# Pass A on the tensor engine: bookkeeping of PSUM bank semaphores for skipped stages, and accumulation flags of the attention output

A Trainium2 kernel in raw Bass, reviewed for correctness before it was run.

## The reference

~~~python
import numpy as np
import jax
import jax.numpy as jnp
def _softmax(x, axis=-1):
    return jax.nn.softmax(x, axis=axis)
def _gelu(x):
    return jax.nn.gelu(x, approximate=True)
def _silu(x):
    return jax.nn.silu(x)
def _sigmoid(x):
    return jax.nn.sigmoid(x)
def _layernorm(x, axis=-1, eps=1e-05):
    m = jnp.mean(x, axis=axis, keepdims=True)
    v = jnp.var(x, axis=axis, keepdims=True)
    return (x - m) / jnp.sqrt(v + eps)
def _scatter_add(tgt, idx, src, axis=0):
    return tgt.at[idx].add(src)
def _segment_sum(src, seg, n):
    return jax.ops.segment_sum(src, seg, n)
kernel_name = 'mk_recurrent_d1_jaxref_r4_78e0d2'
def setup_inputs(seed: int=0):
    np.random.seed(seed)
    _w = jnp.asarray
    def _L0_attn_setup():
        import jax, jax.numpy as jnp
        import numpy as np
        EMBED = 512
        HEADS = 16
        HEAD_DIM = EMBED // HEADS
        CHUNK = 128
        BASE = 10000.0
        EPS = 1e-06
        def _alibi_log_decay(h):
            slopes = 2.0 ** (-8.0 * (jnp.arange(h, dtype=jnp.float32) + 1.0) / h)
            return -slopes
        def _lrpe_rotate(x):
            b, n, h, d = x.shape
            half = d // 2
            theta = BASE ** (-2.0 * jnp.arange(half, dtype=jnp.float32) / d)
            ang = jnp.arange(n, dtype=jnp.float32)[:, None] * theta[None, :]
            cos = jnp.cos(ang)[None, :, None, :]
            sin = jnp.sin(ang)[None, :, None, :]
            x1, x2 = (x[..., :half], x[..., half:])
            return jnp.concatenate([x1 * cos - x2 * sin, x1 * sin + x2 * cos], axis=-1)
        def _lightning_attn(q, k, v, log_lam):
            b, n, h, d = q.shape
            C = CHUNK
            nc = n // C
            qc = q.reshape(b, nc, C, h, d).transpose(1, 0, 2, 3, 4)
            kc = k.reshape(b, nc, C, h, d).transpose(1, 0, 2, 3, 4)
            vc = v.reshape(b, nc, C, h, d).transpose(1, 0, 2, 3, 4)
            i = jnp.arange(C, dtype=jnp.float32)
            diff = i[:, None] - i[None, :]
            D = jnp.where(diff[None] >= 0, jnp.exp(log_lam[:, None, None] * diff[None]), 0.0)
            decay_q = jnp.exp(log_lam[None, :] * (i[:, None] + 1.0))
            decay_k = jnp.exp(log_lam[None, :] * (C - 1.0 - i[:, None]))
            lam_C = jnp.exp(log_lam * C)
            def step(S, qkv):
                qi, ki, vi = qkv
                scores = jnp.einsum('bthd,bshd->bhts', qi, ki) * D[None]
                o_intra = jnp.einsum('bhts,bshd->bthd', scores, vi)
                o_inter = jnp.einsum('bthd,bhde->bthe', qi * decay_q[None, :, :, None], S)
                S_new = lam_C[None, :, None, None] * S + jnp.einsum('bshd,bshe->bhde', ki * decay_k[None, :, :, None], vi)
                return (S_new, o_intra + o_inter)
            S0 = jnp.zeros((b, h, d, d), q.dtype)
            _, o = jax.lax.scan(step, S0, (qc, kc, vc))
            return o.transpose(1, 0, 2, 3, 4).reshape(b, n, h, d)
        def _gated_group_rmsnorm(o, gate, weight):
            b, n, d = o.shape
            x = o * jax.nn.sigmoid(gate)
            xg = x.reshape(b, n, HEADS, HEAD_DIM)
            ms = jnp.mean(xg * xg, axis=-1, keepdims=True)
            xg = xg * jax.lax.rsqrt(ms + EPS)
            return xg.reshape(b, n, d) * weight
        key = jax.random.key(seed)
        ks = jax.random.split(key, 8)
        b, n, d = (2, 512, EMBED)
        std = 0.02
        return {'x': jax.random.normal(ks[0], (b, n, d), jnp.float32), 'Wq': jax.random.normal(ks[1], (d, d), jnp.float32) * std, 'Wk': jax.random.normal(ks[2], (d, d), jnp.float32) * std, 'Wv': jax.random.normal(ks[3], (d, d), jnp.float32) * std, 'Wo': jax.random.normal(ks[4], (d, d), jnp.float32) * std, 'Wg1': jax.random.normal(ks[5], (d, HEAD_DIM), jnp.float32) * std, 'Wg2': jax.random.normal(ks[6], (HEAD_DIM, d), jnp.float32) * std, 'norm_weight': jnp.ones((d,), jnp.float32)}
    _L0_attn_in = _L0_attn_setup()
    def _L0_ffn_setup():
        import jax, jax.numpy as jnp
        import numpy as np
        B, S, D = (1, 512, 512)
        F = 128
        E = 16
        K = 4
        def _swiglu(x, wg, wu, wd):
            return jax.nn.silu(x @ wg) * (x @ wu) @ wd
        key = jax.random.key(seed)
        ks = jax.random.split(key, 10)
        s = 0.02
        return {'hidden_states': jax.random.normal(ks[0], (B, S, D), dtype=jnp.float32), 'gate_w': jax.random.normal(ks[1], (E, D), dtype=jnp.float32) * s, 'Wg': jax.random.normal(ks[2], (E, D, F), dtype=jnp.float32) * s, 'Wu': jax.random.normal(ks[3], (E, D, F), dtype=jnp.float32) * s, 'Wd': jax.random.normal(ks[4], (E, F, D), dtype=jnp.float32) * s, 'sWg': jax.random.normal(ks[5], (D, F), dtype=jnp.float32) * s, 'sWu': jax.random.normal(ks[6], (D, F), dtype=jnp.float32) * s, 'sWd': jax.random.normal(ks[7], (F, D), dtype=jnp.float32) * s, 'shared_gate_w': jax.random.normal(ks[8], (D, 1), dtype=jnp.float32) * s}
    _L0_ffn_in = _L0_ffn_setup()
    _d = {'L0_attn_x': _L0_attn_in['x'], 'L0_attn_Wq': _L0_attn_in['Wq'], 'L0_attn_Wk': _L0_attn_in['Wk'], 'L0_attn_Wv': _L0_attn_in['Wv'], 'L0_attn_Wo': _L0_attn_in['Wo'], 'L0_attn_Wg1': _L0_attn_in['Wg1'], 'L0_attn_Wg2': _L0_attn_in['Wg2'], 'L0_attn_norm_weight': _L0_attn_in['norm_weight'], 'L0_ffn_gate_w': _L0_ffn_in['gate_w'], 'L0_ffn_Wg': _L0_ffn_in['Wg'], 'L0_ffn_Wu': _L0_ffn_in['Wu'], 'L0_ffn_Wd': _L0_ffn_in['Wd'], 'L0_ffn_sWg': _L0_ffn_in['sWg'], 'L0_ffn_sWu': _L0_ffn_in['sWu'], 'L0_ffn_sWd': _L0_ffn_in['sWd'], 'L0_ffn_shared_gate_w': _L0_ffn_in['shared_gate_w']}
    _x0 = _d['L0_attn_x']
    _d['L0_attn_x'] = jax.random.normal(jax.random.fold_in(jax.random.key(seed), 1), (8, 512, 512), dtype=_x0.dtype)
    del _x0
    return _d
def reference(L0_attn_x, L0_attn_Wq, L0_attn_Wk, L0_attn_Wv, L0_attn_Wo, L0_attn_Wg1, L0_attn_Wg2, L0_attn_norm_weight, L0_ffn_gate_w, L0_ffn_Wg, L0_ffn_Wu, L0_ffn_Wd, L0_ffn_sWg, L0_ffn_sWu, L0_ffn_sWd, L0_ffn_shared_gate_w):
    def _L0_attn_ref(x, Wq, Wk, Wv, Wo, Wg1, Wg2, norm_weight):
        import jax, jax.numpy as jnp
        import numpy as np
        EMBED = 512
        HEADS = 16
        HEAD_DIM = EMBED // HEADS
        CHUNK = 128
        BASE = 10000.0
        EPS = 1e-06
        def _alibi_log_decay(h):
            slopes = 2.0 ** (-8.0 * (jnp.arange(h, dtype=jnp.float32) + 1.0) / h)
            return -slopes
        def _lrpe_rotate(x):
            b, n, h, d = x.shape
            half = d // 2
            theta = BASE ** (-2.0 * jnp.arange(half, dtype=jnp.float32) / d)
            ang = jnp.arange(n, dtype=jnp.float32)[:, None] * theta[None, :]
            cos = jnp.cos(ang)[None, :, None, :]
            sin = jnp.sin(ang)[None, :, None, :]
            x1, x2 = (x[..., :half], x[..., half:])
            return jnp.concatenate([x1 * cos - x2 * sin, x1 * sin + x2 * cos], axis=-1)
        def _lightning_attn(q, k, v, log_lam):
            b, n, h, d = q.shape
            C = CHUNK
            nc = n // C
            qc = q.reshape(b, nc, C, h, d).transpose(1, 0, 2, 3, 4)
            kc = k.reshape(b, nc, C, h, d).transpose(1, 0, 2, 3, 4)
            vc = v.reshape(b, nc, C, h, d).transpose(1, 0, 2, 3, 4)
            i = jnp.arange(C, dtype=jnp.float32)
            diff = i[:, None] - i[None, :]
            D = jnp.where(diff[None] >= 0, jnp.exp(log_lam[:, None, None] * diff[None]), 0.0)
            decay_q = jnp.exp(log_lam[None, :] * (i[:, None] + 1.0))
            decay_k = jnp.exp(log_lam[None, :] * (C - 1.0 - i[:, None]))
            lam_C = jnp.exp(log_lam * C)
            def step(S, qkv):
                qi, ki, vi = qkv
                scores = jnp.einsum('bthd,bshd->bhts', qi, ki) * D[None]
                o_intra = jnp.einsum('bhts,bshd->bthd', scores, vi)
                o_inter = jnp.einsum('bthd,bhde->bthe', qi * decay_q[None, :, :, None], S)
                S_new = lam_C[None, :, None, None] * S + jnp.einsum('bshd,bshe->bhde', ki * decay_k[None, :, :, None], vi)
                return (S_new, o_intra + o_inter)
            S0 = jnp.zeros((b, h, d, d), q.dtype)
            _, o = jax.lax.scan(step, S0, (qc, kc, vc))
            return o.transpose(1, 0, 2, 3, 4).reshape(b, n, h, d)
        def _gated_group_rmsnorm(o, gate, weight):
            b, n, d = o.shape
            x = o * jax.nn.sigmoid(gate)
            xg = x.reshape(b, n, HEADS, HEAD_DIM)
            ms = jnp.mean(xg * xg, axis=-1, keepdims=True)
            xg = xg * jax.lax.rsqrt(ms + EPS)
            return xg.reshape(b, n, d) * weight
        b, n, d = x.shape
        q = (x @ Wq).reshape(b, n, HEADS, HEAD_DIM)
        k = (x @ Wk).reshape(b, n, HEADS, HEAD_DIM)
        v = (x @ Wv).reshape(b, n, HEADS, HEAD_DIM)
        q = jax.nn.silu(q)
        k = jax.nn.silu(k)
        q = _lrpe_rotate(q)
        k = _lrpe_rotate(k)
        log_lam = _alibi_log_decay(HEADS)
        o = _lightning_attn(q, k, v, log_lam).reshape(b, n, d)
        gate = x @ Wg1 @ Wg2
        o = _gated_group_rmsnorm(o, gate, norm_weight)
        return o @ Wo
    def _L0_ffn_ref(hidden_states, gate_w, Wg, Wu, Wd, sWg, sWu, sWd, shared_gate_w):
        import jax, jax.numpy as jnp
        import numpy as np
        B, S, D = (1, 512, 512)
        F = 128
        E = 16
        K = 4
        def _swiglu(x, wg, wu, wd):
            return jax.nn.silu(x @ wg) * (x @ wu) @ wd
        bsz, seq_len, dim = hidden_states.shape
        flat = hidden_states.reshape(-1, dim)
        T = flat.shape[0]
        router_logits = flat @ gate_w.T
        router_probs = jax.nn.softmax(router_logits.astype(jnp.float32), axis=-1)
        routing_weights, selected_experts = jax.lax.top_k(router_probs, K)
        routing_weights = routing_weights / routing_weights.sum(axis=-1, keepdims=True)
        routing_weights = routing_weights.astype(hidden_states.dtype)
        comb = jnp.sum(jax.nn.one_hot(selected_experts, E, dtype=flat.dtype) * routing_weights[..., None], axis=1)
        mixed = jnp.zeros_like(flat)
        for e in range(E):
            out_e = _swiglu(flat, Wg[e], Wu[e], Wd[e])
            mixed = mixed + comb[:, e:e + 1] * out_e
        shared = _swiglu(flat, sWg, sWu, sWd)
        shared_gate = jax.nn.sigmoid(flat @ shared_gate_w)
        return (mixed + shared * shared_gate).reshape(bsz, seq_len, dim)
    x = L0_attn_x
    xn = _layernorm(x, axis=-1)
    s = _L0_attn_ref(xn, L0_attn_Wq, L0_attn_Wk, L0_attn_Wv, L0_attn_Wo, L0_attn_Wg1, L0_attn_Wg2, L0_attn_norm_weight)
    g = _silu(_L0_ffn_ref(xn, L0_ffn_gate_w, L0_ffn_Wg, L0_ffn_Wu, L0_ffn_Wd, L0_ffn_sWg, L0_ffn_sWu, L0_ffn_sWd, L0_ffn_shared_gate_w))
    x = x + s * g
    return x
_drawn_inputs = setup_inputs
def setup_inputs(seed=0):
    import zlib
    import numpy as np
    out = dict(_drawn_inputs(seed))
    spreads = {'L0_attn_norm_weight': (1.0, 0.6)}
    factors = {'L0_attn_Wq': 8.0,
     'L0_attn_Wk': 8.0,
     'L0_attn_Wv': 8.0,
     'L0_attn_Wo': 8.0,
     'L0_attn_Wg1': 8.0,
     'L0_attn_Wg2': 8.0,
     'L0_ffn_gate_w': 8.0,
     'L0_ffn_Wg': 8.0,
     'L0_ffn_Wu': 8.0,
     'L0_ffn_Wd': 8.0,
     'L0_ffn_sWg': 8.0,
     'L0_ffn_sWu': 8.0,
     'L0_ffn_sWd': 8.0,
     'L0_ffn_shared_gate_w': 8.0}
    for name, (base, spread) in spreads.items():
        noise = np.random.default_rng([zlib.crc32(name.encode()), seed]).standard_normal(out[name].shape)
        drawn = base * np.exp(spread * noise) if base else spread * noise
        out[name] = jnp.asarray(drawn.astype(out[name].dtype))
    for name, factor in factors.items():
        out[name] = (out[name] * factor).astype(out[name].dtype)
    return out
~~~

## The kernel before

This version failed with a semaphore race:

~~~text
SemaphoreRace: PE (I-3511) increments semaphore 107:bank7_full from 13 to 14 and is not ordered after Activation (I-1284)'s wait for it >= 13, which can be met by PE (I-3488) (incremented it to 13) and also by this update: on hardware the wait may pass after either.
~~~

Parts that the change does not touch are left out, as marked.

~~~python
import concourse.bass as bass
from concourse import mybir
from contextlib import ExitStack
import numpy as np
F32 = mybir.dt.float32
F16 = mybir.dt.float16
I32 = mybir.dt.int32
ALU = mybir.AluOpType
ACT = mybir.ActivationFunctionType
AXX = mybir.AxisListType.X
ABSMAX = bass.bass_isa.ReduceOp.absmax
P = 128
NB, SEQ, DM = 8, 512, 512
NTOK = NB * SEQ
NT = NTOK // P
TPB = SEQ // P
DC = DM // P
NH, HD = 16, 32
HQ = P // HD
NG = NH // HQ
E, TOPK, FF = 16, 4, 128
NE = E + 1
REG = NTOK + P
CT = NTOK * TOPK // P + E
CTILES = CT + NT
ROWS = E * REG + NTOK + (CT - NTOK * TOPK // P) * P
WEXP = 2 * DC * 2 * FF + 2 * DM
GU = 2 * FF
XS = 256.0
LN_EPS, RMS_EPS = 1e-5, 1e-6
NKIND = 8
NROUTE = 47
NSMALL = 64
SWAP = [(i + HD // 2) % HD for i in range(HD)]
TAB = {}
# ... lines 36 to 40 left out
NTAB = _at
# ... lines 42 to 96 left out
def build(nc, x, wq, wk, wv, wo, w_small, wg2, norm_w, w_gate, w_up, w_down, tab_d, tab16_d, out):
    ctx = ExitStack()
    with ctx:
        def sb(name, shape, dt, where=ctx):
            return where.enter_context(nc.sbuf_tensor(name, shape, dt))
        def sem(name):
            return ctx.enter_context(nc.semaphore(name))
        xg = nc.dram_tensor("expert_rows", [ROWS, 2 * DM], F16, kind="Internal").ap()
        yg = nc.dram_tensor("expert_outputs", [CTILES * P, DM], F32, kind="Internal").ap()
        s_d = nc.dram_tensor("attention_out", [NTOK, DM], F32, kind="Internal").ap()
        bank = [ctx.enter_context(nc.psum_tensor(f"bank{i}", [P, 512], F32)) for i in range(8)]
# ... lines 108 to 228 left out
        LOOP = {}
        def lsem(name, n, rows=1):
            LOOP[name] = (sem(name), n, rows)
        USE, UPB = pass_a_banks()
# ... lines 233 to 253 left out
        def wait(eng, name, r, m):
            value = at(name, r, m)
            if not (isinstance(value, int) and value <= 0):
                eng.wait_ge(S(name), value)
        def apart(eng):
            eng.nop(nofuse=True)
        def full(stage):
            return S(f"bank{USE[stage][0]}_full")
        def filled(eng, r, *stage, row=0):
            i, k = USE[stage]
            wait(eng, f"bank{i}_full", (r[0], r[1] + row - ahead(stage)), k + 1)
        READER = {}
        for j in range(TPB):
# ... lines 267 to 283 left out
        BEFORE = {}
        for i in range(8):
            mine = sorted((s for s in USE if USE[s][0] == i), key=lambda s: USE[s][1])
            for n, s in enumerate(mine):
                BEFORE[s] = (mine[n - 1], -1 if n == 0 else 0)
        def emptied(eng, turn, *stage):
            before, row = BEFORE[stage]
            while isinstance(turn[0], int) and turn[0] == NB - 1 and row == 0 and ahead(before):
                before, row = BEFORE[before]
            name, m = READER[before]
            wait(eng, name, (turn[0], turn[1] + row + ahead(before)), m)
        scattered = sem("scattered")
        tab_in = sem("tab_in")
# ... lines 297 to 360 left out
        XH, XL, HT, GUB, YB = 0, 1, 2, 3, 5
        @block.sync
        def _(sp):
# ... lines 364 to 373 left out
            FIRST = (-1, 1)
# ... lines 375 to 377 left out
            sp.dma_start(nw[:, :], norm_w.rearrange("(c p) -> p c", p=P),
                         allow_slow_non_contiguous=True).then_inc(tab_in, 16)
            sp.dma_start(wg2_sb[HD:2 * HD, :], wg2).then_inc(tab_in, 16)
            for i, w in ((3, wo), (0, wq), (1, wk), (2, wv)):
# ... lines 382 to 395 left out
            for j in range(TPB):
                store_x(FIRST, j)
            def turn_of_a(b, last=False):
                row, following = (b, 0), (b, 1)
                wait(sp, "raw_max", row, 0)
# ... lines 401 to 446 left out
            sp.wait_ge(meta_ready, 2)
            def load_rows(t, k, first=False):
                row = sp.value_load(row_i[0:1, bass.ds(t, 1)], min_val=0, max_val=ROWS - P)
                if not first:
# ... lines 451 to 485 left out
        def _(pool):
# ... lines 487 to 527 left out
            pool.wait_ge(tab_in, 48)
            def turn_of_a(b, last=False):
                row, following = (b, 0), (b, 1)
                for u in range(2 * NG):
# ... lines 532 to 579 left out
        def _(act):
# ... lines 581 to 597 left out
            def small_read(r):
                filled(act, r, "small", 0)
                filled(act, r, "gate", NG - 1, row=-1)
                act.activation(gT[:, :], bank[USE["small", 0][0]][0:NSMALL, :], ACT.Copy,
                               scale=inv_x[0:NSMALL, 4:5]).then_inc(S("gT_ready"), 1)
            def exponents(r):
# ... lines 604 to 606 left out
            def silu_qk(r, u):
                filled(act, r, "qk", u)
                wait(act, "swap_done", r, u - 1)
                wait(act, "cos_done", r, u - 1)
                act.activation(qs[:, u % 2, :], bank[USE["qk", u][0]][:, :], ACT.Silu,
                               scale=ix(u // NG)).then_inc(S("qs_ready"), 1)
            def values(r, j):
                filled(act, r, "v", j)
                if j == 0:
                    filled(act, r, "o", TPB - 1, row=-1)
                    filled(act, r, "kv", TPB - 2, row=-1)
                act.activation(v_sb[:, j, :], bank[USE["v", j][0]][:, :], ACT.Copy,
                               scale=ix(2)).then_inc(S("v_ready"), 1)
            def gates(r, g):
                filled(act, r, "gate", g)
                wait(act, "og_ready", r, 0)
                act.activation(sig[:, g, :], bank[USE["gate", g][0]][:, :],
                               ACT.Sigmoid).then_inc(S("sig_ready"), 1)
            def squares(r, c):
                wait(act, "og_ready", r, c + 1)
                if c:
                    filled(act, r, "ms", c - 1)
                else:
                    filled(act, r, "ms", TPB - 1, row=-1)
                act.activation(sq[:, :], og[:, :], ACT.Square).then_inc(S("sq_ready"), 1)
            def roots(r, c):
                filled(act, r, "ms", c)
                wait(act, "rec_done", r, c)
                act.activation(std[:, :], bank[USE["ms", c][0]][:, :], ACT.Sqrt, bias=rms_eps[:, 0:1],
                               scale=1 / (HD * XS ** 2)).then_inc(S("std_ready"), 1)
            def high_o(r, c):
                wait(act, "on_ready", r, c + 1)
                if c:
                    filled(act, r, "wo", c - 1)
                else:
                    filled(act, r, "wo", TPB - 1, row=-1)
                act.activation(oT[:, 0, :, :].rearrange("p g n -> p (g n)"), on[:, :],
                               ACT.Copy).then_inc(S("ohi_ready"), 1)
            def finish(r, c):
                filled(act, r, "wo", c)
                wait(act, f"s_out{c % 2}", r, 16 * (c // 2))
                act.activation(s_sb[:, c % 2, :], bank[USE["wo", c][0]][:, :], ACT.Copy,
                               scale=ix(3)).then_inc(S("s_ready"), 1)
            high((-1, 1), 0)
# ... lines 651 to 669 left out
            silu_qk((-1, 1), 1)
            def turn_of_a(b, last=False):
                row, following = (b, 0), (b, 1)
                for u in range(2, 2 * NG):
# ... lines 674 to 679 left out
                for c in range(1, TPB):
                    if c == 3 and not last:
                        turn_high(following, 0)
                        high(following, 3)
# ... lines 684 to 688 left out
                    finish(row, c - 1)
                    if c == 1 and not last:
                        high(following, 0)
                        high(following, 1)
                    if c == 2 and not last:
                        high(following, 2)
                roots(row, TPB - 1)
# ... lines 696 to 703 left out
            with act.Fori(0, NB - 1) as b:
                turn_of_a(b)
            turn_of_a(NB - 1, last=True)
            barrier(act, a_done)
            act.wait_ge(csc_ready, 1)
# ... lines 709 to 722 left out
            def silu_gate(t, k):
                act.wait_ge(gu_done, t + 1)
                act.activation(sg[:, k % 2, :], bank[GUB + k % 2][:, 0:FF], ACT.Silu,
                               scale=inv_x[:, 5:6]).then_inc(sg_ready, 1)
            def h_high(t, k):
                act.wait_ge(h_ready, t + 1)
                act.activation(h16[:, k % 2, 0, :], hf[:, k % 2, :], ACT.Copy).then_inc(h_hi, 1)
            def y_read(t, k):
                act.wait_ge(y_done, t + 1)
                act.wait_ge(y_out[k], t * 4 + (16 - 4 * k))
                act.activation(y_sb[:, k, :], bank[YB + k % 2][:, :], ACT.Copy,
                               scale=csc[:, 1:2]).then_inc(y_ready, 1)
            def tiles_of(base, first=False, last=False):
                for k in range(4):
                    t = base + k
                    silu_gate(t, k)
                    if not (last and k == 3):
                        x_high(t + 1, (k + 1) % 4)
                    if not (first and k == 0):
                        y_read(t - 1, (k - 1) % 4)
                    h_high(t, k)
            x_high(0, 0)
            tiles_of(0, first=True)
            with act.Fori(1, NC4 - 1) as g:
                tiles_of(g * 4)
            tiles_of(CTILES - 4, last=True)
            y_read(CTILES - 1, 3)
            barrier(act, c_done)
# ... lines 751 to 757 left out
        def _(dve):
# ... lines 759 to 765 left out
            def moments(r, j):
# ... lines 767 to 770 left out
                wait(dve, "rstd_ready", r, j + 1 - TPB)
                apart(dve)
                dve.bn_aggr(mv[:, j, :], stats[:, j, :]).then_inc(S("mv_ready"), 1)
            def normalize(r, j):
# ... lines 775 to 779 left out
            def turn_low(r, j):
                filled(dve, r, "xl", j)
                if j == 0:
                    filled(dve, r, "v", TPB - 1, row=-1)
                dve.tensor_copy(xT[:, 1, :, j * P:(j + 1) * P],
                                half(USE["xl", j][0])[:, 0:DM].rearrange("p (c n) -> p c n", c=DC),
                                ).then_inc(S("xTl_ready"), 1)
            def logits(r):
                filled(dve, r, "rt", 0)
                wait(dve, "exp_ready", r, 0)
                dve.tensor_copy(lg[:, :, :], bank[USE["rt", 0][0]][:, 0:TPB * 32].rearrange(
                    "p (j n) -> p j n", j=TPB)[:, :, 0:E + 1]).then_inc(S("logits_ready"), 1)
                wait(dve, "logits_ready", r, 1)
# ... lines 793 to 816 left out
            dve.tensor_reduce(amax[:, 3:4], stage[:, 3, :], AXX, ALU.max,
                              apply_absolute_value=True).then_inc(amax_ready, 1)
            for i in range(3):
                dve.wait_ge(w_in[i], 16)
                dve.tensor_reduce(amax[:, i:i + 1], stage[:, i, :], AXX, ALU.max,
                                  apply_absolute_value=True).then_inc(amax_ready, 1)
            dve.wait_ge(small_in, 16)
            dve.tensor_reduce(amax[:, 4:5], raw_small[:, :], AXX, ALU.max,
                              apply_absolute_value=True).then_inc(amax_ready, 1)
            dve.wait_ge(last_in, 48)
            dve.tensor_reduce(amax[:, 5:8], raw_last[:, :, :], AXX, ALU.max,
                              apply_absolute_value=True).then_inc(amax_ready, 1)
            def powers(lo, hi, chain, n):
                k = slice(lo, hi)
# ... lines 831 to 856 left out
            logits((-1, 1))
            def turn_of_a(b, last=False):
                row, following = (b, 0), (b, 1)
                def rotate(u):
                    wait(dve, "qs_ready", row, u + 1)
                    apart(dve)
                    dve.stream_shuffle(qswap[:, :], qs[:, u % 2, :], SWAP).then_inc(S("swap_done"), 1)
                    wait(dve, "swap_done", row, u + 1)
# ... lines 865 to 881 left out
                wait(dve, "exp_ready", row, 2)
                apart(dve)
                for j in range(TPB):
                    step(dve.max(m8[:, j, :], pp[:, j, 0:E]))
# ... lines 886 to 890 left out
                settle()
                apart(dve)
                for j in range(TPB):
                    step(dve.match_replace(marked[:, j, :], msel[:, j, :], pp[:, j, :], -2.0))
# ... lines 895 to 906 left out
                filled(dve, row, "rank", 0)
                ranks = bank[USE["rank", 0][0]][:, 0:2 * TPB * E].rearrange("p (a j n) -> p a j n", a=2, j=TPB)
                for j in range(TPB):
                    step(dve.tensor_tensor(count[:, j + 1, :], count[:, j, :], ranks[:, 1, j, :], ALU.add))
# ... lines 911 to 919 left out
                settle()
                apart(dve)
                for j in range(TPB):
                    step(dve.max(k8[:, j, :], key[:, j, :]))
# ... lines 924 to 939 left out
                def decayed_keys(c):
                    filled(dve, row, "kt", c)
                    filled(dve, row, "kv", (c - 1) % (TPB - 1), row=-1 if c == 0 else 0)
                    dve.tensor_tensor(kd[:, :], bank[USE["kt", c][0]][:, :], T("dk"),
                                      ALU.mult).then_inc(S("kd_ready"), 1)
                def masked(c, h):
                    filled(dve, row, "sc", c, h)
                    if h == 0:
                        filled(dve, row, "o", (c - 1) % TPB, row=-1 if c == 0 else 0)
                    dve.tensor_tensor(probs[:, h, :], bank[USE["sc", c, h][0]][:, :],
                                      T("mask")[:, h * NG * P:(h + 1) * NG * P],
                                      ALU.mult).then_inc(S("probs_ready"), 1)
                def gated(c):
# ... lines 953 to 957 left out
                    dve.tensor_tensor(og[:, :].rearrange("p (g n) -> p g n", g=NG),
                                      bank[USE["o", c][0]][:, :].rearrange("p (g n) -> p g n", g=NG),
                                      sig[:, :, c * P:(c + 1) * P], ALU.mult).then_inc(S("og_ready"), 1)
                def new_state(c):
                    filled(dve, row, "kv", c)
                    dve.tensor_tensor(state_in[:, :], bank[USE["kv", c][0]][:, :], T("bd"),
                                      ALU.mult).then_inc(S("kv_read"), 1)
                    if c == 0:
                        filled(dve, row, "o", TPB - 1, row=-1)
                        wait(dve, "kv_read", row, 1)
                        dve.tensor_copy(state[:, :], state_in[:, :]).then_inc(S("state_ready"), 1)
                    else:
                        dve.tensor_tensor(state[:, :], state[:, :], T("lam"),
                                          ALU.mult).then_inc(S("state_decayed"), 1)
# ... lines 972 to 975 left out
                def normed(c):
                    wait(dve, "std_ready", row, c + 1)
                    apart(dve)
                    dve.reciprocal(on[:, :], std[:, :]).then_inc(S("rec_done"), 1)
                    wait(dve, "rec_done", row, c + 1)
# ... lines 981 to 984 left out
                    wait(dve, "ohi_ready", row, c + 1)
                    apart(dve)
                    dve.tensor_tensor(oT[:, 1, :, :].rearrange("p g n -> p (g n)"), on[:, :],
                                      oT[:, 0, :, :].rearrange("p g n -> p (g n)"),
                                      ALU.subtract).then_inc(S("olo_ready"), 1)
                def magnitudes(k):
                    wait(dve, "raw_in", row, LOOP["raw_in"][1])
                    wait(dve, "am_ready", row, 0)
                    dve.tensor_reduce(am_new[:, k:k + 1], stage[:, k, 0:2 * DM], AXX, ALU.max,
                                      apply_absolute_value=True).then_inc(S("raw_max"), 1)
                for c in range(TPB):
                    if c < TPB - 1:
                        decayed_keys(c)
                    for h in range(HQ):
                        masked(c, h)
                        if c == TPB - 1 and not last:
                            if h == 0:
                                normalize(following, 3)
# ... lines 1003 to 1027 left out
            with dve.Fori(0, NB - 1) as b:
                turn_of_a(b)
            turn_of_a(NB - 1, last=True)
            wait(dve, "route", (NB - 1, 0), NROUTE)
            dve.tensor_copy(count_i[:, :], count[:, TPB, :]).then_inc(counts_ready, 1)
# ... lines 1033 to 1059 left out
            for e in range(E):
                end = tsum[0:1, 4, e:e + 1]
                cstep(dve.scalar_tensor_tensor(expert_f[:, :], tiles, end, expert_f[:, :], ALU.is_ge, ALU.add))
                cstep(dve.tensor_scalar(ge[:, :], tiles, end, tcnt[0:1, e:e + 1], ALU.is_ge, ALU.mult))
                cstep(dve.tensor_tensor(before_f[:, :], before_f[:, :], ge[:, :], ALU.add))
            cstep(dve.tensor_tensor(local_f[:, :], tiles, before_f[:, :], ALU.subtract))
# ... lines 1066 to 1091 left out
            def hidden(t, k, fresh):
                dve.wait_ge(sg_ready, t + 1)
                if not fresh:
                    dve.wait_ge(h_hi, t - 1)
                dve.scalar_tensor_tensor(hf[:, k % 2, :], bank[GUB + k % 2][:, FF:2 * FF], csc[:, 0:1],
                                         sg[:, k % 2, :], ALU.mult, ALU.mult).then_inc(h_ready, 1)
                dve.wait_ge(h_hi, t + 1)
                dve.tensor_tensor(h16[:, k % 2, 1, :], hf[:, k % 2, :], h16[:, k % 2, 0, :],
                                  ALU.subtract).then_inc(h_lo, 1)
            def h_read(t, k):
                dve.wait_ge(h_turned, t + 1)
                dve.tensor_copy(hT[:, k % 2, :, :],
                                half(HT)[:, 0:2 * P].rearrange("p (a n) -> p a n", a=2)).then_inc(hT_ready, 1)
            def tiles_of(base, first=False, last=False):
                for k in range(4):
                    t = base + k
                    if not (first and k == 0):
                        h_read(t - 1, (k - 1) % 4)
                    if not (last and k == 3):
                        x_low(t + 1, (k + 1) % 4)
                    hidden(t, k, first and k < 2)
            x_low(0, 0)
            tiles_of(0, first=True)
            with dve.Fori(1, NC4 - 1) as g:
                tiles_of(g * 4)
            tiles_of(CTILES - 4, last=True)
            h_read(CTILES - 1, 3)
            barrier(dve, c_done)
            def fetch(i, k):
                dve.tensor_copy(idx[:, k, :], yrows[:, bass.ds(i * TOPK, TOPK)]).then_inc(idx_ready, 1)
            def combine(i, k, last=False):
                n5 = TOPK + 1
                dve.wait_ge(gathered[k], i * 32 + (64 - 32 * k))
                dve.wait_ge(d_in[k], i * 24 + (48 - 24 * k))
                for n in range(n5):
                    wcol = w_all[:, bass.ds(i * n5 + n, 1)]
                    if n == 0:
                        ins = dve.tensor_scalar(acc[:, k, n, :], ygat[:, k, n, :], wcol, None, ALU.mult)
                    else:
                        src = ygat[:, k, n, :] if n < TOPK else ysh[:, k, :]
                        ins = dve.scalar_tensor_tensor(acc[:, k, n, :], src, wcol, acc[:, k, n - 1, :],
                                                       ALU.mult, ALU.add)
                    ins.then_inc(acc_done, 1)
                    dve.wait_ge(acc_done, i * n5 + (n + 1))
                if not last:
                    fetch(i + 2, k)
            def close(i, k, fresh):
                dve.wait_ge(silu_done, i + 1)
                dve.tensor_tensor(prod[:, k, :], gate_s[:, k, :], s_x[:, k, :], ALU.mult).then_inc(prod_done, 1)
                dve.wait_ge(prod_done, i + 1)
                if not fresh:
                    dve.wait_ge(res_out[k], i * 8 - 8 * k)
                dve.tensor_tensor(res[:, k, :], prod[:, k, :], x_d[:, k, :], ALU.add).then_inc(res_ready, 1)
            fetch(0, 0)
            fetch(1, 1)
            for k in range(2):
                combine(k, k)
                close(k, k, True)
            with dve.Fori(1, NT // 2 - 1) as g:
                for k in range(2):
                    combine(g * 2 + k, k)
                    close(g * 2 + k, k, False)
            for k in range(2):
                combine(NT - 2 + k, k, last=True)
                close(NT - 2 + k, k, False)
        @block.tensor
        def _(pe):
            credit(pe, [f"bank{i}_full" for i in range(8)])
            ident = T("ident")
            head_ones = T("bd")[:, 0:P]
            def dst(*stage):
                return bank[USE[stage][0]]
            ORDER = pass_a_order()
            def pass_over(start, end):
                for i in range(8):
                    n = sum(1 for s in ORDER[start:end] if USE[s][0] == i)
                    if n:
                        pe.sem_inc(S(f"bank{i}_full"), n)
            def rows_to_columns(turn, j):
                for s, lo, ready in (("xh", 0, "xhi_ready"), ("xl", DM, "xlo_ready")):
                    emptied(pe, turn, s, j)
                    wait(pe, ready, (turn[0], turn[1] + 1), j + 1)
                    for c in range(DC):
                        last = pe.transpose(half(USE[s, j][0])[:, c * P:(c + 1) * P],
                                            x16[:, j, lo + c * P:lo + (c + 1) * P], ident16)
                    last.then_inc(full((s, j)), 1)
            def project_qk(turn, u):
                w, g = w16["qk"[u // NG]], u % NG
                emptied(pe, turn, "qk", u)
                sum_products(pe, dst("qk", u)[:, :], pair3(
                    lambda a_, c: w[:, a_, c, g * P:(g + 1) * P],
                    lambda a_, c: xT[:, a_, c, :], DC)).then_inc(full(("qk", u)), 1)
            def small_products(turn):
                wait(pe, "xTh_ready", (turn[0], turn[1] + 1), TPB)
                wait(pe, "xTl_ready", (turn[0], turn[1] + 1), TPB)
                emptied(pe, turn, "small", 0)
                sum_products(pe, dst("small", 0)[0:NSMALL, :], pair3(
                    lambda a_, c: ws16[:, a_, c, :], lambda a_, c: xT[:, a_, c, :], DC)).then_inc(full(("small", 0)), 1)
                project_qk(turn, 0)
                emptied(pe, turn, "rt", 0)
                wait(pe, "gT_ready", (turn[0], turn[1] + 1), 1)
                apart(pe)
                for j in range(TPB):
                    last = pe.transpose(dst("rt", 0)[:, j * 32:j * 32 + E + 1],
                                        gT[0:E + 1, j * P:(j + 1) * P], ident[0:E + 1, 0:E + 1])
                last.then_inc(full(("rt", 0)), 1)
                project_qk(turn, 1)
            before = (-1, 0)
            pass_over(0, ORDER.index(("xh", 0)))
            pe.wait_ge(tab16_in, 16)
            for j in range(TPB):
                rows_to_columns(before, j)
                here = ORDER.index(("xl", j)) + 1
                pass_over(here, ORDER.index(("xh", j + 1)) if j < TPB - 1 else ORDER.index(("small", 0)))
            pe.wait_ge(tab_in, 48)
            pe.wait_ge(whi_ready, 5)
            pe.wait_ge(wlo_ready, 5)
            small_products(before)
            pass_over(ORDER.index(("qk", 1)) + 1, len(ORDER))
            def turn_of_a(b, last=False):
                row = (b, 0)
                for u in range(2, 6):
                    project_qk(row, u)
                emptied(pe, row, "rank", 0)
                wait(pe, "chosen_ready", row, 1)
                for a_, m in enumerate((earlier, ones16)):
                    ins = pe.matmul(dst("rank", 0)[:, a_ * TPB * E:(a_ + 1) * TPB * E], m,
                                    chosen[:, :, :].rearrange("p j n -> p (j n)"), start=True, stop=True)
                ins.then_inc(full(("rank", 0)), 1)
                for u in range(6, 2 * NG):
                    project_qk(row, u)
                for j in range(TPB):
                    emptied(pe, row, "v", j)
                    sum_products(pe, dst("v", j)[:, :], pair3(
                        lambda a_, c: xT[:, a_, c, j * P:(j + 1) * P],
                        lambda a_, c: w16["v"][:, a_, c, :], DC)).then_inc(full(("v", j)), 1)
                for g in range(NG):
                    emptied(pe, row, "gate", g)
                    pe.matmul(dst("gate", g)[:, :], wg2_sb[HD:2 * HD, g * P:(g + 1) * P], gT[HD:2 * HD, :],
                              start=True, stop=True).then_inc(full(("gate", g)), 1)
                def front(c):
                    cols = slice(c * P, (c + 1) * P)
                    if c < TPB - 1:
                        if c == 0:
                            wait(pe, "qk_ready", row, 2 * NG)
                        emptied(pe, row, "kt", c)
                        for g in range(NG):
                            ins = pe.transpose(dst("kt", c)[:, g * P:(g + 1) * P], qkT[:, NG + g, cols], ident)
                        ins.then_inc(full(("kt", c)), 1)
                    for h in range(HQ):
                        rows = slice(h * HD, (h + 1) * HD)
                        emptied(pe, row, "sc", c, h)
                        for g in range(NG):
                            ins = pe.matmul(dst("sc", c, h)[:, g * P:(g + 1) * P], qkT[rows, NG + g, cols],
                                            qkT[rows, g, cols], start=True, stop=True)
                        ins.then_inc(full(("sc", c, h)), 1)
                        if c == TPB - 1:
                            if last:
                                pass_over(ORDER.index(("xh", h)), ORDER.index(("xl", h)) + 1)
                            else:
                                rows_to_columns(row, h)
                def head_sums(c):
                    emptied(pe, row, "ms", c)
                    wait(pe, "sq_ready", row, c + 1)
                    pe.matmul(dst("ms", c)[:, :], head_ones, sq[:, :],
                              start=True, stop=True).then_inc(full(("ms", c)), 1)
                def middle(c):
                    emptied(pe, row, "o", c)
                    if c:
                        wait(pe, "state_ready", row, c)
                        wait(pe, "qd_ready", row, c)
                        for g in range(NG):
                            pe.matmul(dst("o", c)[:, g * P:(g + 1) * P], state[:, g * P:(g + 1) * P],
                                      qd[:, g * P:(g + 1) * P], start=True, stop=False)
                    else:
                        wait(pe, "v_ready", row, TPB)
                    for h in range(HQ):
                        wait(pe, "probs_ready", row, c * HQ + h + 1)
                        for g in range(NG):
                            head = g * HQ + h
                            ins = pe.matmul(dst("o", c)[h * HD:(h + 1) * HD, g * P:(g + 1) * P],
                                            v_sb[:, c, head * HD:(head + 1) * HD],
                                            probs[:, h, g * P:(g + 1) * P], start=(c == 0), stop=True)
                    ins.then_inc(full(("o", c)), 1)
                    if c < TPB - 1:
                        emptied(pe, row, "kv", c)
                        wait(pe, "kd_ready", row, c + 1)
                        for g in range(NG):
                            ins = pe.matmul(dst("kv", c)[:, g * P:(g + 1) * P], kd[:, g * P:(g + 1) * P],
                                            v_sb[:, c, g * P:(g + 1) * P], start=True, stop=True)
                        ins.then_inc(full(("kv", c)), 1)
                def project_o(c):
                    wait(pe, "ohi_ready", row, c + 1)
                    wait(pe, "olo_ready", row, c + 1)
                    emptied(pe, row, "wo", c)
                    sum_products(pe, dst("wo", c)[:, :], pair3(
                        lambda a_, n: oT[:, a_, n, :], lambda a_, n: w16["o"][:, a_, n, :],
                        DC)).then_inc(full(("wo", c)), 1)
                for c in range(TPB):
                    front(c)
                    if c:
                        head_sums(c - 1)
                    middle(c)
                    if c:
                        project_o(c - 1)
                head_sums(TPB - 1)
                if last:
                    pass_over(ORDER.index(("small", 0)), ORDER.index(("qk", 1)) + 1)
                else:
                    small_products(row)
                project_o(TPB - 1)
            with pe.Fori(0, NB - 1) as b:
                turn_of_a(b)
            turn_of_a(NB - 1, last=True)
            barrier(pe, a_done)
            pe.wait_ge(meta_ready, 2)
            pe.wait_ge(e_hi, 3 * NE)
            pe.wait_ge(e_lo, 3 * NE)
            def weights_at(t):
                return pe.value_load(off_i[0:1, bass.ds(t, 1)], min_val=0, max_val=E * WEXP)
            def turn(t, k, fresh):
                if not fresh:
                    pe.wait_ge(xTc_hi, t)
                    pe.wait_ge(xTc_lo, t)
                pe.wait_ge(xin_ready[k], t * 4 + (16 - 4 * k))
                for i, dst in enumerate((half(XH), half(XL))):
                    for c in range(DC):
                        last = pe.transpose(dst[:, c * P:(c + 1) * P],
                                            xin[:, k, i * DM + c * P:i * DM + (c + 1) * P], ident16)
                last.then_inc(turned, 1)
            def gate_up(t, k, off, fresh):
                pe.wait_ge(xTc_hi, t + 1)
                pe.wait_ge(xTc_lo, t + 1)
                if not fresh:
                    pe.wait_ge(h_ready, t - 1)
                sum_products(pe, bank[GUB + k % 2][:, 0:GU], pair3(
                    lambda a_, c: xTc[:, k % 2, a_, c, :],
                    lambda a_, c: we[:, bass.ds(off + (a_ * DC + c) * GU, GU)], DC)).then_inc(gu_done, 1)
            def turn_h(t, k, fresh):
                pe.wait_ge(h_hi, t + 1)
                pe.wait_ge(h_lo, t + 1)
                if not fresh:
                    pe.wait_ge(hT_ready, t)
                for a_ in range(2):
                    last = pe.transpose(half(HT)[:, a_ * P:(a_ + 1) * P], h16[:, k % 2, a_, :], ident16)
                last.then_inc(h_turned, 1)
            def down(t, k, off, fresh):
                pe.wait_ge(hT_ready, t + 1)
                if not fresh:
                    pe.wait_ge(y_ready, t - 1)
                sum_products(pe, bank[YB + k % 2][:, :], pair3(
                    lambda a_, c: hT[:, k % 2, a_, :],
                    lambda a_, c: we[:, bass.ds(off + 2 * DC * GU + a_ * DM, DM)], 1)).then_inc(y_done, 1)
            def tiles_of(base, first=False, last=False):
                before = None if first else weights_at(base - 1)
                for k in range(4):
                    t = base + k
                    off = weights_at(t)
                    gate_up(t, k, off, first and k < 2)
                    if before is not None:
                        turn_h(t - 1, (k - 1) % 4, first and k == 1)
                    if not (last and k == 3):
                        turn(t + 1, (k + 1) % 4, False)
                    if before is not None:
                        down(t - 1, (k - 1) % 4, before, first and k < 3)
                    before = off
                return before
            turn(0, 0, True)
            tiles_of(0, first=True)
            with pe.Fori(1, NC4 - 1) as g:
                tiles_of(g * 4)
            off = tiles_of(CTILES - 4, last=True)
            turn_h(CTILES - 1, 3, False)
            down(CTILES - 1, 3, off, False)
            barrier(pe, c_done)
def expert_part(we, e, a_, k):
# ... lines 1368 to 1375 left out
_INS = ["x", "wq", "wk", "wv", "wo", "w_small", "wg2", "norm_w", "w_gate", "w_up", "w_down", "tab", "tab16"]
def kernel(L0_attn_x, L0_attn_Wq, L0_attn_Wk, L0_attn_Wv, L0_attn_Wo, L0_attn_Wg1, L0_attn_Wg2,
# ... lines 1378 to 1380 left out
    from concourse.bass_utils import run_bass_kernel_spmd as _run
    small = np.zeros((DM, NSMALL), np.float32)
    small[:, 0:E] = np.asarray(L0_ffn_gate_w).T
    small[:, E:E + 1] = np.asarray(L0_ffn_shared_gate_w)
    small[:, HD:2 * HD] = np.asarray(L0_attn_Wg1)
    def with_shared(w, shared):
        return np.concatenate([np.asarray(w), np.asarray(shared)[None]], axis=0)
    tab, tab16 = tables()
    given = dict(
        x=np.asarray(L0_attn_x).reshape(NTOK, DM), wq=L0_attn_Wq, wk=L0_attn_Wk, wv=L0_attn_Wv, wo=L0_attn_Wo,
        w_small=small, wg2=L0_attn_Wg2, norm_w=L0_attn_norm_weight,
        w_gate=with_shared(L0_ffn_Wg, L0_ffn_sWg), w_up=with_shared(L0_ffn_Wu, L0_ffn_sWu),
        w_down=with_shared(L0_ffn_Wd, L0_ffn_sWd), tab=tab, tab16=tab16)
    nc = _bacc.Bacc("TRN2", target_bir_lowering=False, num_devices=1)
    arrays, args = {}, []
    for name in _INS:
        v = np.ascontiguousarray(given[name])
        arrays[f"in_{name}_dram"] = v
        args.append(nc.dram_tensor(f"in_{name}_dram", v.shape, mybir.dt.from_np(v.dtype), kind="ExternalInput").ap())
    args.append(nc.dram_tensor("out_0_dram", (NTOK, DM), F32, kind="ExternalOutput").ap())
# ... lines 1401 to 1404 left out
~~~

## The change

Pass A counts every fill of a PSUM bank on `bank{i}_full`. The turn before the first batch and the last turn skip some stages, and `pass_over` advances the counts for those. It now takes the turn and waits through `emptied` until the bank's previous content has been read before it raises the count. The attention output `o` becomes one accumulation group per bank: it opens on the first column block and closes on the last, so the carried-state product and the masked-score products add up in all four blocks.

~~~diff
--- before.py
+++ after.py
@@ -1161,13 +1161,15 @@
             head_ones = T("bd")[:, 0:P]
             def dst(*stage):
                 return bank[USE[stage][0]]
             ORDER = pass_a_order()
-            def pass_over(start, end):
+            def pass_over(turn, start, end):
                 for i in range(8):
-                    n = sum(1 for s in ORDER[start:end] if USE[s][0] == i)
-                    if n:
-                        pe.sem_inc(S(f"bank{i}_full"), n)
+                    mine = [s for s in ORDER[start:end] if USE[s][0] == i]
+                    if mine:
+                        emptied(pe, turn, *mine[0])
+                        apart(pe)
+                        pe.sem_inc(S(f"bank{i}_full"), len(mine))
             def rows_to_columns(turn, j):
                 for s, lo, ready in (("xh", 0, "xhi_ready"), ("xl", DM, "xlo_ready")):
                     emptied(pe, turn, s, j)
                     wait(pe, ready, (turn[0], turn[1] + 1), j + 1)
@@ -1196,19 +1198,19 @@
                                         gT[0:E + 1, j * P:(j + 1) * P], ident[0:E + 1, 0:E + 1])
                 last.then_inc(full(("rt", 0)), 1)
                 project_qk(turn, 1)
             before = (-1, 0)
-            pass_over(0, ORDER.index(("xh", 0)))
+            pass_over(before, 0, ORDER.index(("xh", 0)))
             pe.wait_ge(tab16_in, 16)
             for j in range(TPB):
                 rows_to_columns(before, j)
                 here = ORDER.index(("xl", j)) + 1
-                pass_over(here, ORDER.index(("xh", j + 1)) if j < TPB - 1 else ORDER.index(("small", 0)))
+                pass_over(before, here, ORDER.index(("xh", j + 1)) if j < TPB - 1 else ORDER.index(("small", 0)))
             pe.wait_ge(tab_in, 48)
             pe.wait_ge(whi_ready, 5)
             pe.wait_ge(wlo_ready, 5)
             small_products(before)
-            pass_over(ORDER.index(("qk", 1)) + 1, len(ORDER))
+            pass_over(before, ORDER.index(("qk", 1)) + 1, len(ORDER))
             def turn_of_a(b, last=False):
                 row = (b, 0)
                 for u in range(2, 6):
                     project_qk(row, u)
@@ -1246,9 +1248,9 @@
                                             qkT[rows, g, cols], start=True, stop=True)
                         ins.then_inc(full(("sc", c, h)), 1)
                         if c == TPB - 1:
                             if last:
-                                pass_over(ORDER.index(("xh", h)), ORDER.index(("xl", h)) + 1)
+                                pass_over(row, ORDER.index(("xh", h)), ORDER.index(("xl", h)) + 1)
                             else:
                                 rows_to_columns(row, h)
                 def head_sums(c):
                     emptied(pe, row, "ms", c)
@@ -1261,18 +1263,19 @@
                         wait(pe, "state_ready", row, c)
                         wait(pe, "qd_ready", row, c)
                         for g in range(NG):
                             pe.matmul(dst("o", c)[:, g * P:(g + 1) * P], state[:, g * P:(g + 1) * P],
-                                      qd[:, g * P:(g + 1) * P], start=True, stop=False)
+                                      qd[:, g * P:(g + 1) * P], start=(g == 0), stop=False)
                     else:
                         wait(pe, "v_ready", row, TPB)
                     for h in range(HQ):
                         wait(pe, "probs_ready", row, c * HQ + h + 1)
                         for g in range(NG):
                             head = g * HQ + h
                             ins = pe.matmul(dst("o", c)[h * HD:(h + 1) * HD, g * P:(g + 1) * P],
                                             v_sb[:, c, head * HD:(head + 1) * HD],
-                                            probs[:, h, g * P:(g + 1) * P], start=(c == 0), stop=True)
+                                            probs[:, h, g * P:(g + 1) * P],
+                                            start=(c == 0 and g == 0), stop=(g == NG - 1))
                     ins.then_inc(full(("o", c)), 1)
                     if c < TPB - 1:
                         emptied(pe, row, "kv", c)
                         wait(pe, "kd_ready", row, c + 1)
@@ -1295,9 +1298,9 @@
                     if c:
                         project_o(c - 1)
                 head_sums(TPB - 1)
                 if last:
-                    pass_over(ORDER.index(("small", 0)), ORDER.index(("qk", 1)) + 1)
+                    pass_over(row, ORDER.index(("small", 0)), ORDER.index(("qk", 1)) + 1)
                 else:
                     small_products(row)
                 project_o(TPB - 1)
             with pe.Fori(0, NB - 1) as b:
~~~

## The check

The check is the build for the chip, then a run in the instruction-level simulator with its race detector on. The run must end, and the outputs must be finite and agree with the reference within bounds. The ways it can end:

A. it passes
B. a data race: two accesses to the same memory (SBUF, PSUM or DRAM) that nothing orders, a PSUM bank conflict among them
C. a semaphore race: a wait that different increments can meet, or an increment or clear that is not ordered with a wait and can change what the wait sees
D. deadlock or hang: instructions wait on each other for ever, whether the build finds the cycle, the simulator stops, or the run times out
E. NaN or inf turns up in an output or on the way
F. wrong values: finite, but they differ from the reference by more than the check allows
G. a read of memory that was never written or still holds another tile's data, or an access out of bounds
H. the build refuses the kernel: no space, an operand or instruction that the hardware rules do not allow, or a check of the builder such as low-precision accumulation
I. the chip stops the program with an error

## The review, before the run

**The old race.** A skipped stage is counted by `pe.sem_inc`, a sequencer instruction. A real fill is counted when its last matmul or transpose completes. The Trainium skill's PSUM page says a sequencer instruction waits only for earlier work to be dispatched, so a bare `sem_inc` can overtake the fill in front of it. An ACT wait for 13 could then be met by the wrong increment. The ids 3488 and 3511 fit the last transpose of an `xh` stage and the `pass_over` after `xl 3`.

**Ordering after the change.** `emptied(pe, turn, *mine[0])` waits for `READER` of the previous stage on that bank. The reader increments only after its own `filled` wait. So the chain is fill, reader's wait, reader's increment, PE wait, `sem_inc`. A guard on the same fill by a third engine is also safe, because the `sem_inc` now follows the fill.

**Several stages skipped at once.** One increment of `len(mine)` follows one wait. Only `mine[0]` can have a real fill in front of it inside the range, so one wait is enough. The total per bank and row is unchanged.

**Turn -1.**
- First range: the predecessor lies in row -2, or in row -1 if it is an `ahead` stage. Those values are either not positive and skipped by `wait`, or met by the start credits. The credit lists of the other engines are not shown.
- After each `xl j`: the range is `sc(3, j+1)`. After `xl 3` it is `ms 2`, `o 3`, `wo 2`, `ms 3`. A predecessor `xh` or `xl` gives a wait on `xTh_ready` or `xTl_ready` of row 0, which the ACT and DVE preambles supply without later PE work. `small_products` needs all four anyway.
- After `qk 1`: only `wo 3`. Even with `qk 1` in front, `silu_qk((-1, 1), 1)` needs only counts at the row's start.
- A real fill after a skipped stage cannot overwrite an unread `xh` or `xl` either, since PE has already waited for that reader.

**Last turn.** `emptied` walks back over `ahead` stages of row 7 that have no readers. The waits are the ones `rows_to_columns` and `small_products` make in other turns, so no new cycle appears. All five calls pass a turn.

**Producers running ahead.** PE may wait for `xTh_ready` at 3 while ACT raises it to 4. Both come from in-order ACT instructions, as `probs_ready` in `middle` comes from in-order DVE instructions. This is not the same case as a `sem_inc` beside an engine completion.

**Accumulation in `o`.** The PSUM page says a starting matmul clears written bits over the whole bank for its quadrants. The old `start=True` on all four state blocks left bits only on block 3, so the score products would have overwritten blocks 0 to 2.
- For c > 0, only g = 0 starts. Blocks 1 to 3 find clear bits and overwrite, then every score product accumulates.
- For c = 0, each h owns quadrant h and starts once at g = 0.
- `stop` on g = 3 closes each quadrant's group. No other matmul touches that bank in between.

**Buffers checked.**
- `probs`: guarded by the previous `o`.
- `kd`: guarded by the previous `kv`.
- `v_sb`: guarded by `o 3` and `kv 2` of the row before.
- `state`: changed only after `kv c`, which follows `o c` on PE.
- `sq`, `std`, `oT`, `gT`, `qs`: each has a guard on its last reader.
- Pass C: GUB, HT, YB and `hT` counts agree over the loop.

**Least trust.** The earlier run stopped around the preamble, so the steady loop and the hand-over to the last turn may never have run under the detector. Guards in omitted lines (`gated`, `normalize`, the Pool engine's `qd` and rotation work) could hide a data race or a second semaphore race. No shown line proves one.

Chances: A 0.43, B 0.16, C 0.16, D 0.08, E 0.02, F 0.08, G 0.03, H 0.03, I 0.01.

Forecast: A

## The result

The version passed the check.

## Why

**The skipped counts.** The failed run reports a PE increment of `bank7_full` from 13 to 14 that nothing ordered after an Activation wait for 13. In the version before, `pass_over` raised the count with a bare `pe.sem_inc(S(f"bank{i}_full"), n)`. No line of `pass_over` tied that increment to the reader of the fill in front of it.

Now `emptied(pe, turn, *mine[0])` comes first. It waits for the `READER` semaphore of the stage before `mine[0]` on that bank. The readers shown, such as `silu_qk` and `turn_low`, wait with `filled(...)` first and increment afterwards. So the reader's wait is over before PE raises the count, and the later increment cannot meet it. The check now passes with the race detector on.

**One wait for a range.** The increment is `len(mine)`, but only `mine[0]` can follow a real fill, because the other stages in the range are skipped too. If the stage before `mine[0]` was itself skipped, the `pass_over` that skipped it has already waited for the reader of any real fill before that one. The totals per bank are those of the old code.

**The turn argument.** The preamble calls pass `before`, which is (-1, 0), and the calls in the last turn pass `row`. With `before` in the last turn, the waits would ask for counts reached long ago, and the increments could again be unordered (not run).

**The last turn.** `emptied` steps back while `turn[0] == NB - 1 and row == 0 and ahead(before)`. That passes over stages of the following row, which are skipped and have no reader there. Without this step PE could wait for a reader that never runs (not run). The pass shows that no such wait remained.

**A second effect.** Outside the last turn, where `emptied` steps back, a real fill that follows a skipped stage asks only about that skipped stage. In the old code `emptied` alone could miss an earlier real fill, here an `xh` or `xl`, whose readers `small_products` waits for anyway. In the new code PE has already waited for that reader inside `pass_over`. Whether the old code would have overwritten anything was not run.

**The bank of `o`.** For c > 0, `start=(g == 0)` clears the written bits of the bank once. The state products of blocks 1 to 3 find clear bits and overwrite, which sets them. The score products, which do not start, then add in all four blocks.

The old `start=True` on every block cleared the bits again each time. After g = 3 only block 3 had set bits, and score products would have replaced the state part in blocks 0 to 2 (not run).

For c = 0, `start=(c == 0 and g == 0)` runs once for each h, and each h writes its own 32-partition quadrant. Writing `start=(g == 0)` in the score products would clear the state part's bits when c > 0, and the state part would be lost.

**Not settled.** No run has only one of the two changes, so the need for each rests on reading plus the one failed run. Which stages the two PE instructions of the old message belong to cannot be counted from the printed lines. Nor is it shown whether `apart(pe)` before the increment is needed.

## On a chip

No run on a chip is shown. The Trainium skill's PSUM page gives written-bit behaviour measured on trn2 that fits the new flags of `o`, and it warns that a sequencer increment does not wait for earlier engine work to complete, which the added wait makes harmless for the fill in front. Engine timing and the accuracy of the activation tables on silicon stay open.

## The review in hindsight

The forecast was right. The deciding step was the chain "fill, reader's wait, reader's increment, PE wait, `sem_inc`", followed by the point that only `mine[0]` can have a real fill in front of it. The account of the written bits in `o` also stands: the agreement with the reference fits it.

One flaw is real. The review says the ids 3488 and 3511 "fit the last transpose of an `xh` stage and the `pass_over` after `xl 3`", and later that the "earlier run stopped around the preamble". Neither was counted out. An Activation waiter alone does not name the stage, since `small_read` and `silu_qk` run on that engine too. The bank table that would help to decide is among the omitted lines. The argument for the fix did not depend on this, because all five calls of `pass_over` got the same wait.

The chance of 0.43 left much room for races in omitted lines such as `gated` and `normalize`. The passing run closes those for the simulator.

## What to carry to other kernels

When a sequencer increment stands in for skipped work, check that it is ordered after the completion of the previous real fill or after the wait of whoever reads that fill; program order on the issuing engine does not do that. Check which stage each wait refers to in the first and last turns, where predecessors may be skipped and have no reader. For several column blocks accumulating in one PSUM bank, check that no matmul after the first in a quadrant starts there while a block there still has products to add, since a start clears the written bits of the whole bank there.
